# A change to a kernel

A Trainium2 kernel in raw Bass for eight cores. Each change is traced through the code before it is run; then its result is given, and at the end why.

## The inputs

The reference program's inputs, by name, type and shape, before any split over the cores:

~~~text
x: float32 [4, 256, 256]
ctx_1024: float32 [4, 256, 128]
L0_attn_Wqkv: float32 [768, 256]
L0_attn_WO: float32 [256, 256]
L0_xattn_Wq: float32 [128, 128]
L0_xattn_bq: float32 [128]
L0_xattn_Wk: float32 [128, 128]
L0_xattn_bk: float32 [128]
L0_ffn_weight: float32 [256, 256]
L0_ffn_bias: float32 [256]
L1_attn_Wq: float32 [2048, 256]
L1_attn_Wk: float32 [512, 256]
L1_attn_Wv: float32 [512, 256]
L1_attn_Wo: float32 [256, 2048]
L1_xattn_in_proj_w: float32 [256, 128]
L1_xattn_conv_w: float32 [256, 4]
L1_xattn_conv_b: float32 [256]
L1_xattn_x_proj_w: float32 [40, 256]
L1_xattn_dt_proj_w: float32 [256, 8]
L1_xattn_dt_proj_b: float32 [256]
L1_xattn_A_log: float32 [256, 16]
L1_xattn_D: float32 [256]
L1_ffn_input2: float32 [256, 256]
L1_ffn_scale: float32 []
L1_ffn_scale1: float32 []
~~~

## The kernel

This version passes the check below. Parts that the changes do not touch are left out, as marked.

~~~python
from contextlib import ExitStack
import numpy as np
import concourse.bass as bass
from concourse import mybir
P = 128
BATCH, T, D = 4, 256, 256
CORES = 8
TT = T // P
KD = D // P
C = 128
H = 16
DH0 = D // H
SPLIT = 4
PAIRS = H // 2
DH1, KVH = 128, 4
GROUP = H // KVH
DI, DS, DC, DR = 256, 16, 4, 8
EH = DI // P
SN = 4
GROUPS = DS // SN
UNITS = EH * GROUPS
ROW_B, ROW_C = 32, 64
ROWS = ROW_C + DS
LN_EPS, Q_EPS = 1e-5, 1e-8
ROUND = 1.5 * 2.0 ** 23
QB = 127.0
F8_MAX, F8_MIN_EXP = 448.0, 2.0 ** -6
F8_ROUND = 1.5 * 2.0 ** 20
F8_OVER = float(np.finfo(np.float32).max) / (F8_MAX + 16.0)
N_ROPE0 = TT * 2 * DH0
COLS = EH * (DC + DS + 3) + 2
AT_ROPE0, AT_IDENT = 0, N_ROPE0
EARLY = N_ROPE0 + P
AT_CAUSAL, AT_PICK, AT_HALF, AT_COLS = 0, P, P + TT * P, P + TT * P + TT
LATE = AT_COLS + COLS
ALU = mybir.AluOpType
ACT = mybir.ActivationFunctionType
F32, F32R, BF16, I32 = mybir.dt.float32, mybir.dt.float32r, mybir.dt.bfloat16, mybir.dt.int32
AX_X = mybir.AxisListType.X
LAG_T, LAG_V = 2, 3
WARM = {"loads": 6, "rope": 7, "drain": 2, "attn_out": 12, "quant": 28, "ffn": 20, "end": 15, "float8": 22}
HEAD_WARM = {1: 1, 2: 2, 3: 2, 4: 2, 5: 1, 6: 1, 7: 2, 8: 2, 9: 2, 10: 2, 11: 2, 12: 2, 13: 2, 14: 2, 15: 2, 16: 2, 17: 1}
AT0 = {"energy": 1, "ctx_max": 2, "ctx_exp": 3, "weights": 4, "ctx_norm": 5, "ctx_T": 6, "silu": 5, "ssm_x": 9, "ssm_dt": 11,
       "soft_in": 12, "float8": 16}
OUT_APART = [13, 15]
# ... lines 46 to 48 left out
    def __init__(self, ap, full, free, jobs):
        self.ap, self.full, self.free = ap, full, free
        self.names = [j if isinstance(j, str) else j[0] for j in jobs]
        self.drains = [1 if isinstance(j, str) else j[1] for j in jobs]
    def filled(self, job):
        return self.names.index(job) + 1
    def before(self, job):
        return sum(self.drains[:self.names.index(job)])
    def after(self, job):
        return sum(self.drains[:self.names.index(job) + 1])
class Steps:
    def __init__(self):
        self.n = 0
    def next(self):
        self.n += 1
        return self.n
def decoder_kernel(nc, dram, out):
    with ExitStack() as ctx:
        def sb(name, shape, dt=F32):
            return ctx.enter_context(nc.sbuf_tensor(name, shape, dt))
        def sem(name):
            return ctx.enter_context(nc.semaphore(name))
        def bank(name, jobs):
            ap = ctx.enter_context(nc.psum_tensor(name, [P, 512], F32))
            return Bank(ap, sem(name + "_full"), sem(name + "_free"), jobs)
# ... lines 74 to 79 left out
        half = late[:, AT_HALF:AT_COLS]
# ... lines 81 to 107 left out
        f1_scale = sb("f1_scale", [P, 2])
# ... lines 109 to 118 left out
        f1_out = sb("f1_out", [P, 4])
# ... lines 120 to 123 left out
        f8_x = turn[:, 0:3 * D].rearrange("p (c n) -> p c n", c=3)
# ... lines 125 to 166 left out
        probs1 = sb("probs1", [P, 3, TT, T])
        f8_w = probs1[:, :, :, :].rearrange("p c t n -> p c (t n)")
        conv_in = sb("conv_in", [P, EH, DC - 1 + T])
        conv = sb("conv", [P, EH, T])
        u = sb("u", [P, EH, T])
        x_dbl = sb("x_dbl", [ROWS, T])
        delta = sb("delta", [P, EH, T])
        du = sb("du", [P, EH, T])
        decay = sb("decay", [P, 2, SN, T])
        drive = sb("drive", [P, 2, SN, T])
        tap = sb("tap", [P, EH, T])
        y_part = sb("y_part", [P, 3, P])
        y_sum = sb("y_sum", [P, EH, P])
        y_half = sb("y_half", [P, EH, P])
        x4 = sb("x4", [P, TT, D])
        z, z_exp, z_sig, zy, gated, z_rows = (probs1[:, k // 2, k % 2, :].rearrange("p (e t) -> p e t", e=EH) for k in range(6))
        x5 = sb("x5", [P, D])
        xq1 = sb("xq1", [P, D], BF16)
        xq1T = sb("xq1T", [P, KD, P], BF16)
        x6 = sb("x6", [P, 1, D])
        resid = sb("resid", [P, TT, D])
        stats = sb("stats", [P, TT, 6])
        mean = sb("mean", [P, TT, 2])
        rstd = sb("rstd", [P, TT])
        root = sb("root", [P, 2, TT])
        guess = sb("guess", [P, 2, TT])
        heads0 = [[f"head{h}" for h in range(H) if h % 3 == r] for r in range(3)]
        heads1 = [[f"b_head{h}" for h in range(H) if h % 2 == r] for r in range(2)]
        work = [bank("work0", ["ctx_qk", "energy", "ctx_T", "ssm_x", "ssm_dt", ("attn_out", 0), ("ctx_out", 0),
                               "ffn", "q0", "k1", "q3", "q4", "q6"] + [f"out{h}" for h in OUT_APART] + ["ffn_c"]),
                bank("work1", ["q1", "q2", "k23", "q5", "q7", "end"])]
        sc = [bank("sc0", ["qk0"] + heads0[0] + [("attn_out", 0), ("ctx_out", 0), "ffn"] + heads1[0]),
              bank("sc1", ["qk1"] + heads0[1] + heads1[1]),
              bank("sc2", ["ssm_in", "qkT2", "qkT5"] + heads0[2] + [("wo", 0)])]
        tp = [bank("tp0", ["qkT0", "qkT3", "qkT6"] + [f"head{h}" for h in range(0, H, 2)] + ["attn_T", "x1_T", "xq_T", "x3_T", "v1_0"]
                   + [f"b_head{h}" for h in range(0, H, 2)] + [("gate_T", 0)]),
              bank("tp1", ["qkT1", "qkT4", "qkT7"] + [f"head{h}" for h in range(1, H, 2)] + ["attn_T", "x1_T", "tern_T", "xq_T", "x3_T", "v1_1"]
                   + [f"b_head{h}" for h in range(1, H, 2)] + ["xq_T_c"])]
        ov = bank("ov", ["v", ("attn", 0), "gamma", "k0"] + [f"out{h}" for h in range(H) if h not in OUT_APART])
        row_bank = [work[0], sc[0]]
        out_bank = [work[0] if h in OUT_APART else ov for h in range(H)]
        q_bank = [work[0] if f"q{p}" in work[0].names else work[1] for p in range(PAIRS)]
# ... lines 209 to 213 left out
        high0, rot0, split0, other_rows = sem("high0"), sem("rot0"), sem("split0"), sem("other_rows")
        max0, max1 = sem("max0"), sem("max1")
        xmax, xattn_ready = sem("xmax"), sem("xattn_ready")
        attn0_ready = sem("attn0_ready")
        x1_ready, x2_ready, xq0_ready, x3_ready, x4_ready = (sem(n) for n in ("x1_ready", "x2_ready", "xq0_ready", "x3_ready", "x4_ready"))
        tern_ready, a_exp, a_ready = sem("tern_ready"), sem("a_exp"), sem("a_ready")
        gamma_sums, gamma_ready, soft_added = sem("gamma_sums"), sem("gamma_ready"), sem("soft_added")
        inv1_ready, norm1 = sem("inv1_ready"), sem("norm1")
        var_ready, log_ready, guess_ready = sem("var_ready"), sem("log_ready"), sem("guess_ready")
        squares_ready = sem("squares_ready")
        time_scaled = sem("time_scaled")
        conv_ready, conv_exp, u_ready = sem("conv_ready"), sem("conv_exp"), sem("u_ready")
        soft_abs, soft_exp, soft_ln, du_ready = sem("soft_abs"), sem("soft_exp"), sem("soft_ln"), sem("du_ready")
        decay_ready, drive_ready, state_ready, state_used = (sem(n) for n in ("decay_ready", "drive_ready", "state_ready", "state_used"))
        y_summed = sem("y_summed")
        z_ready, z_exp_ready, gated_ready, x6_ready = (sem(n) for n in ("z_ready", "z_exp_ready", "gated_ready", "x6_ready"))
        xq1_ready, f1q_ready = sem("xq1_ready"), sem("f1q_ready")
        dve_step, pool_step = sem("dve_step"), sem("pool_step")
        scratch = nc.dram_tensor("rows_scratch", [2, DS * T], F32).ap()
        ROOTS = ["norm_1", "norm_2", "quant", "norm_3", "norm_4", "norm_5", "norm_6"]
        def nth_root(name):
            return ROOTS.index(name) + 1
        def flat(ap):
            return ap.rearrange("p t d -> p (t d)")
        block = ctx.enter_context(nc.Block())
        @block.sync
        def _(sp):
            def load(group, dst, src):
                sp.dma_start(dst, src).then_inc(s_w[group], 16)
            kp = "(k p) n -> p k n"
            for k in range(KD):
# ... lines 245 to 277 left out
            def mm(out_, lhsT, rhs, first, last):
                return pe.matmul(out_, lhsT, rhs, start=first, stop=last)
            def transposes(dst, blocks, idn):
                for k, blk in enumerate(blocks):
                    ins = pe.transpose(dst[:, k * P:(k + 1) * P], blk, idn)
                return ins
            def tiles_T(src):
                return [src[:, t, k * P:(k + 1) * P] for k in range(KD) for t in range(TT)]
            def wait_free(bk, job):
                if bk.before(job):
                    pe.wait_ge(bk.free, bk.before(job))
            def keep_warm(place):
                for _ in range(place if isinstance(place, int) else WARM[place]):
                    mm(work[1].ap[:, :], zeros[:, 0:P], zeros[:, :], True, True)
            def project_qk0(t):
                for k in range(KD):
                    pe.wait_ge(s_w[f"qk_{k}"], 32)
                    ins = mm(sc[t].ap[:, :], xT[:, k, t * P:(t + 1) * P], w_qk0[:, k, :], k == 0, k == KD - 1)
                ins.then_inc(sc[t].full, 1)
            def rows_out(bk, lhsT, rhs):
                for t in range(TT):
                    for k in range(KD):
                        ins = mm(bk.ap[:, t * D:(t + 1) * D], lhsT[:, k, t * P:(t + 1) * P], rhs[:, k, :],
                                 k == 0, k == KD - 1)
                return ins
            def ctx_qk():
                pe.wait_ge(s_w["ctx"], 32)
                for c in range(2):
                    ins = mm(work[0].ap[:, c * T:(c + 1) * T], w_ctx[:, c * C:(c + 1) * C], ctxT[:, :], True, True)
                ins.then_inc(work[0].full, 1)
            def ssm_in():
                for e in range(EH):
                    ins = mm(sc[2].ap[:, e * T:(e + 1) * T], w_ctx[:, 2 * C + e * P:2 * C + (e + 1) * P], ctxT[:, :], True, True)
                ins.then_inc(sc[2].full, 1)
            def energy():
                wait_free(work[0], "energy")
                for t in range(TT):
                    ins = mm(work[0].ap[:, t * T:(t + 1) * T], xqk[:, 0, t * P:(t + 1) * P], xqk[:, 1, :], True, True)
                ins.then_inc(work[0].full, 1)
            def ctx_T():
                pe.wait_ge(xattn_ready, 1)
                wait_free(work[0], "ctx_T")
                transposes(work[0].ap, tiles_T(xattn), ident).then_inc(work[0].full, 1)
            def ssm_x():
                pe.wait_ge(u_ready, 1)
                pe.wait_ge(s_w["ssm"], 32)
                wait_free(work[0], "ssm_x")
                for e in range(EH):
                    ins = mm(work[0].ap[0:ROWS, 0:T], w_x[:, e, :], u[:, e, :], e == 0, e == EH - 1)
                ins.then_inc(work[0].full, 1)
            def ssm_dt():
                wait_free(work[0], "ssm_dt")
                for e in range(EH):
                    ins = mm(work[0].ap[:, e * T:(e + 1) * T], w_dt[:, e * P:(e + 1) * P], x_dbl[0:DR, :], True, True)
                ins.then_inc(work[0].full, 1)
            def tern_T():
                pe.wait_ge(tern_ready, 1)
                wait_free(tp[1], "tern_T")
                for k in range(KD):
                    for n in range(KD):
                        ins = pe.transpose(tp[1].ap[:, 0:D].bitcast(BF16)[:, k * D + n * P:k * D + (n + 1) * P],
                                           w_tern[:, n, k * P:(k + 1) * P], ident_h[:, :])
                ins.then_inc(tp[1].full, 1)
            def gamma_rows():
                pe.wait_ge(tern_ready, 1)
                wait_free(ov, "gamma")
                for n in range(KD):
                    ins = mm(ov.ap[:, n * P:(n + 1) * P], ones[:, :], gdiag[:, n, :], True, True)
                ins.then_inc(ov.full, 1)
            def qk_transposes(p):
                bk = qkT_bank[p]
                wait_free(bk, f"qkT{p}")
                blocks = [qk_split[:, t, c, 2 * p:2 * p + 2, :, :].rearrange("p h s d -> p (h s d)")
                          for c in range(2) for t in range(TT)]
                transposes(bk.ap, blocks, ident).then_inc(bk.full, 1)
# ... lines 353 to 363 left out
            def probs_T_a(h):
                bk = tp[h % 2]
                pe.wait_ge(sc[h % 3].free, sc[h % 3].after(f"head{h}"))
                wait_free(bk, f"head{h}")
                transposes(bk.ap, [probs0[:, h % 3, k * P:(k + 1) * P] for k in range(3)], ident).then_inc(bk.full, 1)
# ... lines 369 to 380 left out
            def add_first(bk, job, src):
                wait_free(bk, job)
                mm(bk.ap[:, :], ident, flat(src[:, :, :]), True, False)
            def rows_first(job, src):
                for t, bk in enumerate(row_bank):
                    wait_free(bk, job)
                    mm(bk.ap[:, 0:D], ident, src[:, t, :], True, False)
            def rows_add(job, lhsT, rhs, alone=False):
                for t, bk in enumerate(row_bank):
                    for k in range(KD):
                        if t == 0:
                            wait_T(job, k)
                        ins = mm(bk.ap[:, 0:D], lhsT[:, k, t * P:(t + 1) * P], rhs[:, k, :], alone and k == 0, k == KD - 1)
                    ins.then_inc(bk.full, 1)
# ... lines 395 to 405 left out
            def wait_T(job, k):
                pe.wait_ge(tp[k].free, tp[k].after(job))
            def project_k(groups, bk, job):
                wait_free(bk, job)
                for j, g in enumerate(groups):
                    for k in range(KD):
                        if job == "k0":
                            wait_T("x3_T", k)
                        ins = mm(bk.ap[:, j * T:(j + 1) * T], w_k1[:, k, g * DH1:(g + 1) * DH1],
                                 x3T[:, k, :], k == 0, k == KD - 1)
                ins.then_inc(bk.full, 1)
            def project_v(t):
                wait_free(tp[t], f"v1_{t}")
                for k in range(KD):
                    ins = mm(tp[t].ap[:, :], x3T[:, k, t * P:(t + 1) * P], w_v1[:, k, :], k == 0, k == KD - 1)
                ins.then_inc(tp[t].full, 1)
            def project_q(p):
                bk = q_bank[p]
                wait_free(bk, f"q{p}")
                for j in range(2):
                    for k in range(KD):
                        ins = mm(bk.ap[:, j * T:(j + 1) * T], w_q1[:, k, (2 * p + j) * DH1:(2 * p + j + 1) * DH1],
                                 x3T[:, k, :], k == 0, k == KD - 1)
                ins.then_inc(bk.full, 1)
# ... lines 430 to 441 left out
            def probs_T_b(h):
                pe.wait_ge(norm1, h + 1)
                wait_free(tp[h % 2], f"b_head{h}")
                transposes(tp[h % 2].ap, [probs1[:, h % 3, t, k * P:(k + 1) * P] for k in range(TT) for t in range(TT)],
                           ident).then_inc(tp[h % 2].full, 1)
# ... lines 447 to 457 left out
            def attn_out_b(h):
                pe.wait_ge(out_bank[h].free, out_bank[h].after(f"out{h}"))
                for t in range(TT):
                    ins = mm(sc[2].ap[:, t * D:(t + 1) * D], attn1T[:, h, t * P:(t + 1) * P], w_o1[:, h, :], False,
                             h == H - 1 and t == TT - 1)
                if h == H - 1:
                    ins.then_inc(sc[2].full, 1)
# ... lines 465 to 569 left out
        def _(act):
            def copy(dst, src, scale=1.0):
                return nc.scalar.activation(dst, src, ACT.Copy, scale=scale)
            def drain(bk, job, dst, src=None):
                act.wait_ge(bk.full, bk.filled(job))
                copy(dst, bk.ap[:, :] if src is None else src).then_inc(bk.free, 1)
            def first_half(job, dst):
                drain(tp[0], job, dst[:, 0, :], tp[0].ap[:, 0:P].bitcast(BF16) if dst.dtype == BF16 else tp[0].ap[:, 0:T])
            def inverse_root(name, src, scale, bias, tiles=TT):
                n = nth_root(name)
                nc.scalar.activation(guess[:, 0, 0:tiles], src, ACT.Ln, scale=scale, bias=bias).then_inc(log_ready, 1)
                act.wait_ge(log_ready, n)
                nc.scalar.activation(guess[:, 1, 0:tiles], guess[:, 0, 0:tiles], ACT.Exp, scale=-0.5).then_inc(guess_ready, 1)
            def root_of_variance(name, tiles=TT):
                act.wait_ge(var_ready, sum(r != "quant" for r in ROOTS[:nth_root(name)]))
                inverse_root(name, mean[:, 0:tiles, 1], 1.0, eps[:, 0:1], tiles)
            def high_a(t):
                act.wait_ge(rot0, t + 1)
                rot = qk_rot[:, t, :].rearrange("p (c h d) -> p c h d", c=2, d=DH0)
                for c in range(2):
                    dst = qk_split[:, t, c, :, 0:2, :] if c == 0 else qk_split[:, t, c, :, 0:3:2, :]
                    src = rot[:, c, :, :].unsqueeze(2).to_broadcast([P, H, 2, DH0])
                    copy(dst.bitcast(F32R), src, DH0 ** -0.5 if c == 0 else 1.0).then_inc(high0, 1)
            def qkT_drain(p):
                bk, rows = qkT_bank[p], SPLIT * DH0
                act.wait_ge(bk.full, bk.filled(f"qkT{p}"))
                for r in range(2):
                    mine = slice(r * rows, (r + 1) * rows)
                    copy(qT0[mine, p, r, :], bk.ap[mine, 0:T])
                copy(kT0[:, p, :, :], bk.ap[:, T:2 * T].rearrange("p (t n) -> p t n", t=TT)).then_inc(bk.free, 1)
            def exp_a(h):
                act.wait_ge(max0, h + 1)
                bk = sc[h % 3]
                for t in range(TT):
                    cols_ = slice(t * P, t * P + (t + 1) * P)
                    ins = nc.scalar.activation(probs0[:, h % 3, cols_], bk.ap[:, cols_], ACT.Exp,
                                               bias=neg_max0[:, h, t:t + 1], accum_out=sums0[:, h, t:t + 1])
                ins.then_inc(bk.free, 1)
            def drain_a(h):
                drain(tp[h % 2], f"head{h}", probsT0[:, h % 3, :], tp[h % 2].ap[:, 0:3 * P])
            def weight_sums():
                act.wait_ge(s_w["ffn0"], 32)
                for n in range(KD):
                    ins = nc.scalar.activation(tern[:, n, :], w_f0[:, n, :], ACT.Abs, accum_out=gamma[:, n:n + 1])
                ins.then_inc(gamma_sums, 1)
            def ctx_bias():
                act.wait_ge(s_w["late"], 16)
                act.wait_ge(work[0].full, work[0].filled("ctx_qk"))
                for c in range(2):
                    ins = nc.scalar.activation(xqk[:, c, :], work[0].ap[:, c * T:(c + 1) * T], ACT.Identity, bias=b_x[:, c:c + 1])
                ins.then_inc(work[0].free, 1)
            def ctx_exp():
                act.wait_ge(xmax, 1)
                for t in range(TT):
                    ins = nc.scalar.activation(xattn[:, t, :], work[0].ap[:, t * T:(t + 1) * T], ACT.Exp,
                                               bias=xneg[:, t:t + 1], accum_out=xsum[:, t:t + 1])
                ins.then_inc(work[0].free, 1)
            def silu_exp(k):
                if k == 0:
                    act.wait_ge(conv_ready, 1)
                else:
                    act.wait_ge(conv_exp, k)
                dst, src = ((sig[:, 0, :, :], conv[:, :, :]), (sig[:, 1, :, :], sig[:, 0, :, :]), (sig[:, 0, :, :], sig[:, 1, :, :]))[k]
                nc.scalar.activation(dst, src, ACT.Ln if k == 1 else ACT.Exp, scale=1.0 if k == 1 else -1.0,
                                     bias=1.0 if k == 1 else 0.0).then_inc(conv_exp, 1)
            def softplus_in():
                act.wait_ge(work[0].full, work[0].filled("ssm_dt"))
                for e in range(EH):
                    ins = nc.scalar.activation(soft[:, 0, e, :], work[0].ap[:, e * T:(e + 1) * T], ACT.Identity, bias=b_dt[:, e:e + 1])
                ins.then_inc(work[0].free, 1)
            def softplus():
                act.wait_ge(soft_abs, 1)
                nc.scalar.activation(soft[:, 2, :, :], soft[:, 1, :, :], ACT.Exp, scale=-1.0).then_inc(soft_exp, 1)
                act.wait_ge(soft_exp, 1)
                nc.scalar.activation(soft[:, 3, :, :], soft[:, 2, :, :], ACT.Ln, bias=1.0).then_inc(soft_ln, 1)
            def decays(n):
                g, e = divmod(n, EH)
                if n == 0:
                    act.wait_ge(soft_added, 1)
                    act.wait_ge(a_ready, 1)
                if n >= 2:
                    act.wait_ge(state_ready, n - 1)
                for j in range(SN):
                    ins = nc.scalar.activation(decay[:, n % 2, j, 1:T], delta[:, e, 1:T], ACT.Exp,
                                               scale=a_neg[:, e, g * SN + j:g * SN + j + 1])
                ins.then_inc(decay_ready, 1)
            def exp_b(h):
                act.wait_ge(max1, h + 1)
                bk = sc[h % 2]
                if h >= 3:
                    act.wait_ge(tp[(h - 3) % 2].full, tp[(h - 3) % 2].filled(f"b_head{h - 3}"))
                for t in range(TT):
                    ins = nc.scalar.activation(probs1[:, h % 3, t, :], bk.ap[:, t * T:(t + 1) * T], ACT.Exp,
                                               bias=neg_max1[:, h, t:t + 1], accum_out=sums1[:, h, t:t + 1])
                ins.then_inc(bk.free, 1)
            def norm_b(h):
                act.wait_ge(inv1_ready, h + 1)
                for t in range(TT):
                    ins = copy(probs1[:, h % 3, t, :], probs1[:, h % 3, t, :], inv1[:, h, t:t + 1])
                ins.then_inc(norm1, 1)
            def drain_b(h):
                if h >= 2:
                    act.wait_ge(out_bank[h - 2].full, out_bank[h - 2].filled(f"out{h - 2}"))
                drain(tp[h % 2], f"b_head{h}", probsT1[:, h % 2, :, :].rearrange("p k t -> p (k t)"))
            def out_drain(h):
                drain(out_bank[h], f"out{h}", attn1T[:, h, :], out_bank[h].ap[:, 0:T])
# ... lines 676 to 679 left out
            act.wait_ge(sc[2].full, sc[2].filled("ssm_in"))
            copy(conv_in[:, :, DC - 1:], sc[2].ap[:, :].rearrange("p (e t) -> p e t", e=EH), half[:, 1:2]).then_inc(time_scaled, 1)
            drain(ov, "v", flat(v0[:, :, :]))
            ctx_bias()
            for p in range(0, 6, 2):
                qkT_drain(p)
            for s in range(H + LAG_T):
# ... lines 687 to 698 left out
                if s == AT0["weights"]:
                    weight_sums()
                    nc.scalar.activation(a_neg[:, :, :], a_log[:, :, :], ACT.Exp).then_inc(a_exp, 1)
            first_half("attn_T", attn0T)
            softplus()
# ... lines 704 to 717 left out
            decays(1)
            for s in range(H + LAG_V):
                if s < H:
                    exp_b(s)
                if s == 1:
                    for t in range(TT):
                        drain(tp[t], f"v1_{t}", v1[:, t, :])
                if 1 <= s <= H:
                    norm_b(s - 1)
                if 0 <= s - LAG_T < H:
                    drain_b(s - LAG_T)
                if 0 <= s - LAG_V:
                    out_drain(s - LAG_V)
                if s in DECAYS1:
                    decays(DECAYS1[s])
            root_of_variance("norm_4")
            act.wait_ge(z_ready, TT)
            nc.scalar.activation(z_exp[:, :, :], z[:, :, :], ACT.Exp, scale=-1.0).then_inc(z_exp_ready, 1)
            act.wait_ge(z_exp_ready, 1)
            nc.scalar.activation(z_sig[:, :, :], z_exp[:, :, :], ACT.Ln, bias=1.0).then_inc(z_exp_ready, 1)
            act.wait_ge(z_exp_ready, 2)
            nc.scalar.activation(z_exp[:, :, :], z_sig[:, :, :], ACT.Exp, scale=-1.0).then_inc(z_exp_ready, 1)
            root_of_variance("norm_5", 1)
            drain(tp[1], "xq_T_c", xq1T[:, :, :].rearrange("p k t -> p (k t)"), tp[1].ap[:, 0:P].bitcast(BF16))
            root_of_variance("norm_6", 1)
            act.wait_ge(x6_ready, 1)
            act.dma_start(out.rearrange("p (a f) -> p a f", a=1), x6[:, :, :]).then_inc(y_stored, 16)
            act.wait_ge(y_stored, 16)
        @block.vector
        def _(dve):
            steps, turns = Steps(), []
            v = nc.vector
            def second_half(job, dst):
                dve.wait_ge(tp[1].full, tp[1].filled(job))
                v.tensor_copy(dst[:, 1, :], tp[1].ap[:, 0:P].bitcast(BF16) if dst.dtype == BF16 else tp[1].ap[:, 0:T])\
                    .then_inc(tp[1].free, 1)
            def newton(name, dst, tiles=TT):
                a, g = root[:, 1, 0:tiles], guess[:, 1, 0:tiles]
                dve.wait_ge(guess_ready, nth_root(name))
                for t in range(tiles):
                    v.scalar_tensor_tensor(a[:, t:t + 1], g[:, t:t + 1], root[:, 0, t:t + 1], g[:, t:t + 1], ALU.mult, ALU.mult)\
                        .then_inc(dve_step, 1)
                    n = steps.next()
                dve.wait_ge(dve_step, n)
                v.scalar_tensor_tensor(dst, a, 1.5, g, ALU.add, ALU.mult).then_inc(dve_step, 1)
                dve.wait_ge(dve_step, steps.next())
            def norm(name, rows, dst, ready, filled=None, meanwhile=None):
                row_root(name, rows, filled, meanwhile)
                normalise(rows, dst, ready)
            def normalise(rows, dst, ready):
                for t, src in enumerate(rows):
                    v.tensor_scalar(dst[:, t, :], src, mean[:, t, 0:1], rstd[:, t:t + 1], ALU.subtract, ALU.mult).then_inc(ready, 1)
            def row_root(name, rows, filled=None, meanwhile=None):
                tiles = len(rows)
                for t, src in enumerate(rows):
                    if filled:
                        dve.wait_ge(*filled[t])
                    v.bn_stats(stats[:, t, :], src).then_inc(dve_step, 1)
                    dve.wait_ge(dve_step, steps.next())
                    ins = v.bn_aggr(mean[:, t, :], stats[:, t, :])
                    if t < tiles - 1:
                        ins.then_inc(dve_step, 1)
                        steps.next()
                ins.then_inc(var_ready, 1)
                dve.wait_ge(var_ready, sum(r != "quant" for r in ROOTS[:nth_root(name)]))
                v.tensor_scalar(root[:, 0, 0:tiles], mean[:, 0:tiles, 1], LN_EPS, -0.5, ALU.add, ALU.mult).then_inc(dve_step, 1)
                dve.wait_ge(dve_step, steps.next())
                if meanwhile:
                    meanwhile()
                newton(name, rstd[:, 0:tiles], tiles)
            def tiles_of(src):
                return [src[:, t, :] for t in range(src.shape[1])]
            def row_tiles(job):
                return [bk.ap[:, 0:D] for bk in row_bank], [(bk.full, bk.filled(job)) for bk in row_bank]
            def rows_of(bk):
                return bk.ap[:, :].rearrange("p (t d) -> p t d", t=TT)
            def rope_0(t):
# ... lines 795 to 811 left out
                dve.wait_ge(bk.free, bk.after(job))
                v.tensor_tensor(qk_rot[:, t, :], rope_a[:, t, 0, :], rope_a[:, t, 1, :], ALU.add).then_inc(rot0, 1)
            def low_0(t):
                rot = qk_rot[:, t, :].rearrange("p (c h d) -> p c h d", c=2, d=DH0)
# ... lines 816 to 847 left out
            def ctx_max():
                dve.wait_ge(work[0].full, work[0].filled("energy"))
                v.tensor_reduce(xneg[:, :], rows_of(work[0]), AX_X, ALU.max, negate=True).then_inc(xmax, 1)
            def ctx_norm():
                dve.wait_ge(work[0].free, work[0].after("energy"))
# ... lines 853 to 860 left out
            def own_time():
                dve.wait_ge(time_scaled, 1)
                late_half = conv_in[:, :, DC - 1 + P:]
                v.scalar_tensor_tensor(late_half, sc[2].ap[:, :].rearrange("p (e t) -> p e t", e=EH)[:, :, 0:P], half[:, 0:1],
                                       late_half, ALU.mult, ALU.add).then_inc(sc[2].free, 1)
            def softplus_abs():
                dve.wait_ge(work[0].free, work[0].after("ssm_dt"))
                v.tensor_scalar(flat(soft[:, 1, :, :]).bitcast(I32), flat(soft[:, 0, :, :]).bitcast(I32), 0x7FFFFFFF, None,
                                ALU.bitwise_and).then_inc(soft_abs, 1)
            def scan(n):
                dve.wait_ge(decay_ready, n + 1)
                dve.wait_ge(drive_ready, n + 1)
                v.tensor_tensor_scan(flat(drive[:, n % 2, :, :]), flat(decay[:, n % 2, :, :]),
                                     flat(drive[:, n % 2, :, :]), 0.0, ALU.mult, ALU.add).then_inc(state_ready, 1)
            def skip_y():
                dve.wait_ge(y_summed, 1)
                for e in range(EH):
                    ins = v.scalar_tensor_tensor(y_half[:, e, :], u[:, e, P:], d_skip[:, e:e + 1], y_sum[:, e, :],
                                                 ALU.mult, ALU.add)
                    if e == 0:
                        ins.then_inc(dve_step, 1)
                        steps.next()
                return ins
            def own_rows():
                own_half(z_rows, rows_of(sc[2])).then_inc(dve_step, 1)
                dve.wait_ge(dve_step, steps.next())
            def own_half(dst, src):
                v.tensor_scalar(dst[:, :, :], src[:, :, 0:P], half[:, 0:1], None, ALU.mult).then_inc(dve_step, 1)
                dve.wait_ge(dve_step, steps.next())
                return v.scalar_tensor_tensor(dst[:, :, :], src[:, :, P:2 * P], half[:, 1:2], dst[:, :, :], ALU.mult, ALU.add)
            def quant_0():
                dve.wait_ge(x2_ready, TT)
                v.tensor_reduce(f0[:, 1, :], x2[:, :, :], AX_X, ALU.max, apply_absolute_value=True).then_inc(dve_step, 1)
                steps.next()
                dve.wait_ge(squares_ready, 1)
                v.tensor_scalar(root[:, 0, :], f0[:, 0, :], -0.5 / D, -0.5 * Q_EPS, ALU.mult, ALU.add).then_inc(dve_step, 1)
                dve.wait_ge(dve_step, steps.next())
                newton("quant", f0[:, 4, :])
                v.tensor_tensor(f0[:, 5, :], f0[:, 1, :], f0[:, 4, :], ALU.mult).then_inc(dve_step, 1)
                dve.wait_ge(dve_step, steps.next())
                v.tensor_scalar(f0[:, 7, :], f0[:, 5, :], 1.0 / QB, Q_EPS, ALU.mult, ALU.add).then_inc(dve_step, 1)
                k = steps.next()
                v.tensor_scalar(f0[:, 6, :], f0[:, 5, :], 1.0 / QB, None, ALU.mult).then_inc(dve_step, 1)
                steps.next()
                dve.wait_ge(dve_step, k)
                v.reciprocal(f0[:, 3, :], f0[:, 7, :]).then_inc(dve_step, 1)
                dve.wait_ge(dve_step, steps.next())
                for t in range(TT):
                    v.tensor_scalar(xn0[:, t, :], x2[:, t, :], f0[:, 4, t:t + 1], f0[:, 3, t:t + 1],
                                    ALU.mult, ALU.mult).then_inc(dve_step, 1)
                    steps.next()
                scaled = steps.n
                for t in range(TT):
                    dve.wait_ge(dve_step, scaled - TT + 1 + t)
                    v.tensor_scalar(xr0[:, t, :], xn0[:, t, :], ROUND, ROUND, ALU.add, ALU.subtract).then_inc(dve_step, 1)
                    steps.next()
                rounded = steps.n
                for t in range(TT):
                    dve.wait_ge(dve_step, rounded - TT + 1 + t)
                    v.tensor_scalar(xq0[:, t, :], xr0[:, t, :], QB, -QB, ALU.min, ALU.max).then_inc(xq0_ready, 1)
            def gamma_drain():
                drain(ov, "gamma", gamma_row[:, :], ov.ap[:, 0:D])
            def residual_3():
                for t, bk in enumerate(row_bank):
                    dve.wait_ge(bk.full, bk.filled("ffn"))
                    v.tensor_tensor(xn0[:, t, :], bk.ap[:, 0:D], gamma_row[:, :], ALU.mult).then_inc(bk.free, 1)
                for t, bk in enumerate(row_bank):
                    dve.wait_ge(bk.free, bk.after("ffn"))
                    v.scalar_tensor_tensor(resid[:, t, :], xn0[:, t, :], f0[:, 6, t:t + 1], x2b[:, t, :],
                                           ALU.mult, ALU.add).then_inc(dve_step, 1)
                    n = steps.next()
                dve.wait_ge(dve_step, n)
            def weight_scales():
                dve.wait_ge(gamma_sums, 1)
                v.tensor_scalar(gamma[:, 0:KD], gamma[:, 0:KD], 1.0 / D, None, ALU.mult).then_inc(dve_step, 1)
                dve.wait_ge(dve_step, steps.next())
                v.tensor_scalar(gamma[:, KD:], gamma[:, 0:KD], Q_EPS, None, ALU.add).then_inc(dve_step, 1)
                dve.wait_ge(dve_step, steps.next())
                v.reciprocal(gamma[:, KD:], gamma[:, KD:]).then_inc(gamma_ready, 1)
            def drain(bk, job, dst, src):
                dve.wait_ge(bk.full, bk.filled(job))
                v.tensor_copy(dst, src).then_inc(bk.free, 1)
            def qkT_drain(p):
                bk, rows = qkT_bank[p], SPLIT * DH0
                dve.wait_ge(bk.full, bk.filled(f"qkT{p}"))
                for r in range(2):
                    mine = slice(r * rows, (r + 1) * rows)
                    v.tensor_copy(qT0[mine, p, r, :], bk.ap[mine, 0:T]).then_inc(dve_step, 1)
                    steps.next()
                v.tensor_copy(kT0[:, p, :, :], bk.ap[:, T:2 * T].rearrange("p (t n) -> p t n", t=TT)).then_inc(bk.free, 1)
            def float8(dst, src, scale, tmp, done, steps_from=0, steps_to=7, parts=1):
                width = src.shape[1] // parts
                for k in range(steps_from, steps_to):
                    for c in range(parts):
                        cut = slice(c * width, (c + 1) * width)
                        t0, t1, t2 = (tmp[:, j, cut] for j in range(3))
                        if k:
                            dve.wait_ge(dve_step, steps.n - (parts - 1 if k < 6 else parts - 1 - c))
                        if k == 0:
                            ins = v.tensor_scalar(t0, src[:, cut], scale, None, ALU.mult)
                        elif k == 1:
                            ins = v.tensor_scalar(t1.bitcast(I32), t0.bitcast(I32), 0x7F800000, None, ALU.bitwise_and)
                        elif k == 2:
                            ins = v.tensor_scalar(t2, t1, F8_MIN_EXP, F8_ROUND, ALU.max, ALU.mult)
                        elif k == 3:
                            ins = v.tensor_tensor(t1, t0, t2, ALU.add)
                        elif k == 4:
                            ins = v.tensor_tensor(t0, t1, t2, ALU.subtract)
                        elif k == 5:
                            ins = v.tensor_scalar(t1, t0, F8_OVER, 0.0, ALU.mult, ALU.mult)
                        else:
                            ins = v.tensor_tensor(dst[:, cut], t0, t1, ALU.add)
                        if k < 6:
                            ins.then_inc(dve_step, 1)
                            steps.next()
                        else:
                            ins.then_inc(done, 1)
            def float8_weights(steps_from, steps_to):
                float8(flat(w_f1q[:, :, :]), flat(w_f1[:, :, :]), f1_scale[:, 1:2], f8_w, f1q_ready, steps_from, steps_to)
            def float8_scales():
                dve.wait_ge(s_w["ffn1"], 48)
                v.reciprocal(f1_out[:, 0:2], f1_scale[:, :]).then_inc(dve_step, 1)
                dve.wait_ge(dve_step, steps.next())
                v.tensor_tensor(f1_out[:, 2:3], f1_out[:, 0:1], f1_out[:, 1:2], ALU.mult).then_inc(dve_step, 1)
                steps.next()
            def rope_bank(bk, job, n, tab, dst):
                dve.wait_ge(bk.full, bk.filled(job))
                if turns:
                    dve.wait_ge(*turns[-1])
                lower = DH1 // 2
                src = bk.ap[:, 0:n * T].rearrange("p (j t) -> p j t", j=n)
                crossed = rope_b[:, 0:n * T].rearrange("p (j t) -> p j t", j=n)
                def table(c, rows):
                    return rope1[rows, c, :].unsqueeze(1).to_broadcast([rows.stop - rows.start, n, T])
                for lo in (0, lower):
                    rows, other = slice(lo, lo + lower), slice(lower - lo, P - lo)
                    v.tensor_tensor(crossed[rows], src[other], table(tab + 1, rows), ALU.mult).then_inc(dve_step, 1)
                    k = steps.next()
                dve.wait_ge(dve_step, k)
                v.tensor_tensor(src, src, table(tab, slice(0, P)), ALU.mult).then_inc(dve_step, 1)
                dve.wait_ge(dve_step, steps.next())
                v.tensor_tensor(dst, src, crossed, ALU.add).then_inc(bk.free, 1)
                turns.append((bk.free, bk.after(job)))
            def rope_k(groups):
                bk, job = k_bank[groups[0]]
                rope_bank(bk, job, len(groups), 2, kT1[:, groups[0]:groups[-1] + 1, :])
            def rope_q(p):
                if p >= 2:
                    h = 2 * (p - 2) + 1
                    dve.wait_ge(sc[h % 2].full, sc[h % 2].filled(f"b_head{h}"))
                rope_bank(q_bank[p], f"q{p}", 2, 0, qT1[:, p % 2, :, :])
            def max_b(h):
                bk = sc[h % 2]
                dve.wait_ge(bk.full, bk.filled(f"b_head{h}"))
                v.tensor_reduce(neg_max1[:, h, :], rows_of(bk), AX_X, ALU.max, negate=True).then_inc(max1, 1)
            def inverse_b(h):
                dve.wait_ge(sc[h % 2].free, sc[h % 2].after(f"b_head{h}"))
                v.reciprocal(inv1[:, h, :], sums1[:, h, :]).then_inc(inv1_ready, 1)
# ... lines 1019 to 1072 left out
            quant_0()
            v.tensor_tensor(x2b[:, :, :], x2[:, :, :], f0_bias[:, :].unsqueeze(1).to_broadcast([P, TT, D]), ALU.add).then_inc(dve_step, 1)
            x2b_step = steps.next()
            second_half("xq_T", xq0T)
# ... lines 1077 to 1088 left out
                if s < H:
                    max_b(s)
                if s >= 1:
                    inverse_b(s - 1)
                if s == 1:
                    rope_k([1])
                if s == 5:
                    rope_k([2, 3])
                if s % 2 == 0 and 2 <= s and s // 2 + 1 < PAIRS:
                    rope_q(s // 2 + 1)
                if s in SCANS1:
                    scan(SCANS1[s])
            skip_y().then_inc(dve_step, 1)
            y_step = steps.next()
            dve.wait_ge(sc[2].full, sc[2].filled("wo"))
            row_root("norm_4", tiles_of(rows_of(sc[2])), meanwhile=own_rows)
            normalise(tiles_of(z_rows), z, z_ready)
            normalise(tiles_of(rows_of(sc[2])), x4, x4_ready)
            dve.wait_ge(z_ready, TT)
            dve.wait_ge(dve_step, y_step)
            v.tensor_tensor(zy[:, :, :], z[:, :, :], y_half[:, :, :], ALU.mult).then_inc(dve_step, 1)
            dve.wait_ge(dve_step, steps.next())
            dve.wait_ge(z_exp_ready, 3)
            v.tensor_tensor(flat(gated[:, :, :]), flat(zy[:, :, :]), flat(z_exp[:, :, :]), ALU.mult).then_inc(gated_ready, 1)
            dve.wait_ge(tp[0].full, tp[0].filled("gate_T"))
            norm("norm_5", [tp[0].ap[:, 0:D]], x5[:, :].unsqueeze(1), dve_step)
            dve.wait_ge(dve_step, steps.next())
            float8(xq1[:, :], x5[:, :], f1_scale[:, 0:1], f8_x, xq1_ready, parts=KD)
            dve.wait_ge(work[0].full, work[0].filled("ffn_c"))
            v.scalar_tensor_tensor(resid[:, 0, :], work[0].ap[:, 0:D], f1_out[:, 2:3], x5[:, :], ALU.mult, ALU.add).then_inc(dve_step, 1)
            dve.wait_ge(dve_step, steps.next())
            norm("norm_6", [resid[:, 0, :]], x6, x6_ready)
        @block.gpsimd
        def _(pool):
            steps = Steps()
            g = nc.gpsimd
            def low_keys():
                pool.wait_ge(high0, 2)
                for s in range(2):
                    ins = g.tensor_tensor(qk_split[:, 0, 1, :, 2 * s + 1, :].bitcast(F32R),
                                          qk_rot[:, 0, D:].rearrange("p (h d) -> p h d", d=DH0),
                                          qk_split[:, 0, 1, :, 0, :], ALU.subtract)
                    if s == 0:
                        ins.then_inc(pool_step, 1)
                        steps.next()
                ins.then_inc(split0, 1)
            def conv_0():
                pool.wait_ge(s_w["late"], 16)
                pool.wait_ge(sc[2].free, sc[2].after("ssm_in"))
                for j in range(DC):
                    for e in range(EH):
                        src = conv_in[:, e, j:j + T]
                        if j == 0:
                            g.tensor_scalar(conv[:, e, :], src, w_conv[:, e, 0:1], b_conv[:, e:e + 1], ALU.mult, ALU.add).then_inc(pool_step, 1)
                        else:
                            g.tensor_scalar(tap[:, e, :], src, w_conv[:, e, j:j + 1], None, ALU.mult).then_inc(pool_step, 1)
                        n = steps.next()
                    if j:
# ... lines 1147 to 1153 left out
            def silu_u():
                pool.wait_ge(conv_exp, 3)
                g.tensor_tensor(flat(u[:, :, :]), flat(conv[:, :, :]), flat(sig[:, 0, :, :]), ALU.mult).then_inc(u_ready, 1)
            def ternary():
                pool.wait_ge(gamma_ready, 1)
                for n in range(KD):
                    g.tensor_scalar(tern[:, n, :], w_f0[:, n, :], gamma[:, KD + n:KD + n + 1], None, ALU.mult).then_inc(pool_step, 1)
                    steps.next()
                    g.tensor_scalar(gdiag[:, n, :], ident, gamma[:, n:n + 1], None, ALU.mult).then_inc(pool_step, 1)
                    k = steps.next()
                pool.wait_ge(pool_step, k)
                g.tensor_scalar(flat(tern[:, :, :]), flat(tern[:, :, :]), ROUND, ROUND, ALU.add, ALU.subtract).then_inc(pool_step, 1)
                pool.wait_ge(pool_step, steps.next())
                g.tensor_scalar(flat(w_tern[:, :, :]), flat(tern[:, :, :]), 1.0, -1.0, ALU.min, ALU.max).then_inc(tern_ready, 1)
                pool.wait_ge(a_exp, 1)
                g.tensor_scalar(flat(a_neg[:, :, :]), flat(a_neg[:, :, :]), -1.0, None, ALU.mult).then_inc(a_ready, 1)
            def softplus_sum():
                x_, e_rest, e_, ln_ = (flat(soft[:, k, :, :]) for k in range(4))
                pool.wait_ge(soft_exp, 1)
                g.tensor_scalar(e_rest, e_, 1.0, 1.0, ALU.add, ALU.subtract).then_inc(pool_step, 1)
                pool.wait_ge(pool_step, steps.next())
                pool.wait_ge(soft_ln, 1)
                g.tensor_tensor(e_rest, e_, e_rest, ALU.subtract).then_inc(pool_step, 1)
                pool.wait_ge(pool_step, steps.next())
                g.tensor_tensor(e_rest, ln_, e_rest, ALU.add).then_inc(pool_step, 1)
                steps.next()
                g.tensor_scalar(e_, x_, 0.0, None, ALU.max).then_inc(pool_step, 1)
                pool.wait_ge(pool_step, steps.next())
                g.tensor_tensor(flat(delta[:, :, :]), e_, e_rest, ALU.add).then_inc(soft_added, 1)
                g.tensor_scalar(tap[:, :, 0:P], u[:, :, 0:P], half[:, 1:2], None, ALU.mult).then_inc(pool_step, 1)
                n = steps.next()
                pool.wait_ge(soft_added, 1)
# ... lines 1186 to 1198 left out
            def read_out(n):
# ... lines 1200 to 1203 left out
                pool.wait_ge(pool_step, steps.next())
                g.tensor_tensor(y_part[:, 0:2, :], st[:, 0:2, :], st[:, 2:4, :], ALU.add).then_inc(state_used, 1)
                pool.wait_ge(state_used, n + 1)
                dst = y_sum[:, e, :] if k == 0 else y_part[:, 2, :]
# ... lines 1208 to 1240 left out
    scale = np.float32(DH1 ** -0.5)
# ... lines 1242 to 1245 left out
def kernel(**inputs):
# ... lines 1247 to 1251 left out
    rows = np.concatenate([np.arange(DR), np.arange(ROW_B, ROW_B + DS), np.arange(ROW_C, ROW_C + DS)])
# ... lines 1253 to 1269 left out
    for core in range(CORES):
# ... lines 1271 to 1277 left out
    dram = {n[3:]: nc.dram_tensor(n, a.shape, _mybir.dt.from_np(a.dtype), kind="ExternalInput").ap() for n, a in feeds[0].items()}
    out = nc.dram_tensor("out_0", (P, D), F32, kind="ExternalOutput").ap()
# ... lines 1280 to 1283 left out
~~~

## The check

Each version is built for the chip and then run in the instruction-level simulator with its race detector on. The run must end, and the outputs must be finite and agree with the reference within bounds. A version can fail by a data race, a semaphore race, a deadlock, NaN or inf, wrong values, a read of memory that it has not written, or a refusal by the build. The simulator fills memory that was never written with NaN and refuses most reads of bytes that still belong to an earlier tile.

## Change 1, to the kernel above

~~~diff
--- before.py
+++ after.py
@@ -179,7 +179,7 @@
         y_sum = sb("y_sum", [P, EH, P])
         y_half = sb("y_half", [P, EH, P])
         x4 = sb("x4", [P, TT, D])
-        z, z_exp, z_sig, zy, gated, z_rows = (probs1[:, k // 2, k % 2, :].rearrange("p (e t) -> p e t", e=EH) for k in range(6))
+        z_exp, z_sig, zy, gated, z_rows = (probs1[:, k // 2, k % 2, :].rearrange("p (e t) -> p e t", e=EH) for k in range(5))
         x5 = sb("x5", [P, D])
         xq1 = sb("xq1", [P, D], BF16)
         xq1T = sb("xq1T", [P, KD, P], BF16)
@@ -190,6 +190,8 @@
         rstd = sb("rstd", [P, TT])
         root = sb("root", [P, 2, TT])
         guess = sb("guess", [P, 2, TT])
+        neg_rstd = sb("neg_rstd", [P, TT])
+        over = sb("over", [P, 3])
         heads0 = [[f"head{h}" for h in range(H) if h % 3 == r] for r in range(3)]
         heads1 = [[f"b_head{h}" for h in range(H) if h % 2 == r] for r in range(2)]
         work = [bank("work0", ["ctx_qk", "energy", "ctx_T", "ssm_x", "ssm_dt", ("attn_out", 0), ("ctx_out", 0),
@@ -226,7 +228,8 @@
         soft_abs, soft_exp, soft_ln, du_ready = sem("soft_abs"), sem("soft_exp"), sem("soft_ln"), sem("du_ready")
         decay_ready, drive_ready, state_ready, state_used = (sem(n) for n in ("decay_ready", "drive_ready", "state_ready", "state_used"))
         y_summed = sem("y_summed")
-        z_ready, z_exp_ready, gated_ready, x6_ready = (sem(n) for n in ("z_ready", "z_exp_ready", "gated_ready", "x6_ready"))
+        neg_rstd_ready, z_exp_ready, gated_ready, x6_ready = (
+            sem(n) for n in ("neg_rstd_ready", "z_exp_ready", "gated_ready", "x6_ready"))
         xq1_ready, f1q_ready = sem("xq1_ready"), sem("f1q_ready")
         dve_step, pool_step = sem("dve_step"), sem("pool_step")
         scratch = nc.dram_tensor("rows_scratch", [2, DS * T], F32).ap()
@@ -731,8 +734,10 @@
                 if s in DECAYS1:
                     decays(DECAYS1[s])
             root_of_variance("norm_4")
-            act.wait_ge(z_ready, TT)
-            nc.scalar.activation(z_exp[:, :, :], z[:, :, :], ACT.Exp, scale=-1.0).then_inc(z_exp_ready, 1)
+            act.wait_ge(neg_rstd_ready, 1)
+            for e in range(EH):
+                ins = nc.scalar.activation(z_exp[:, e, :], z_rows[:, e, :], ACT.Exp, scale=neg_rstd[:, e:e + 1])
+            ins.then_inc(z_exp_ready, 1)
             act.wait_ge(z_exp_ready, 1)
             nc.scalar.activation(z_sig[:, :, :], z_exp[:, :, :], ACT.Ln, bias=1.0).then_inc(z_exp_ready, 1)
             act.wait_ge(z_exp_ready, 2)
@@ -881,13 +886,29 @@
                         ins.then_inc(dve_step, 1)
                         steps.next()
                 return ins
-            def own_rows():
-                own_half(z_rows, rows_of(sc[2])).then_inc(dve_step, 1)
-                dve.wait_ge(dve_step, steps.next())
-            def own_half(dst, src):
-                v.tensor_scalar(dst[:, :, :], src[:, :, 0:P], half[:, 0:1], None, ALU.mult).then_inc(dve_step, 1)
-                dve.wait_ge(dve_step, steps.next())
-                return v.scalar_tensor_tensor(dst[:, :, :], src[:, :, P:2 * P], half[:, 1:2], dst[:, :, :], ALU.mult, ALU.add)
+            def own_centered():
+                src = rows_of(sc[2])
+                for e in range(EH):
+                    v.tensor_scalar(z_rows[:, e, :], src[:, e, 0:P], half[:, 0:1], mean[:, e, 0:1],
+                                    ALU.mult, ALU.subtract).then_inc(dve_step, 1)
+                    n = steps.next()
+                dve.wait_ge(dve_step, n)
+                v.scalar_tensor_tensor(z_rows[:, :, :], src[:, :, P:2 * P], half[:, 1:2], z_rows[:, :, :],
+                                       ALU.mult, ALU.add).then_inc(dve_step, 1)
+                steps.next()
+            def gate(y_step):
+                rows = tiles_of(rows_of(sc[2]))
+                row_root("norm_4", rows, meanwhile=own_centered)
+                v.tensor_scalar(neg_rstd[:, :], rstd[:, :], -1.0, None, ALU.mult).then_inc(neg_rstd_ready, 1)
+                normalise(rows, x4, x4_ready)
+                dve.wait_ge(dve_step, y_step)
+                for e in range(EH):
+                    v.scalar_tensor_tensor(zy[:, e, :], z_rows[:, e, :], rstd[:, e:e + 1], y_half[:, e, :],
+                                           ALU.mult, ALU.mult).then_inc(dve_step, 1)
+                    steps.next()
+                dve.wait_ge(dve_step, steps.n)
+                dve.wait_ge(z_exp_ready, 3)
+                v.tensor_tensor(flat(gated[:, :, :]), flat(zy[:, :, :]), flat(z_exp[:, :, :]), ALU.mult).then_inc(gated_ready, 1)
             def quant_0():
                 dve.wait_ge(x2_ready, TT)
                 v.tensor_reduce(f0[:, 1, :], x2[:, :, :], AX_X, ALU.max, apply_absolute_value=True).then_inc(dve_step, 1)
@@ -975,6 +996,37 @@
                             steps.next()
                         else:
                             ins.then_inc(done, 1)
+            def float8_rows(dst, src, scale, tmp, ready):
+                width = src.shape[1] // KD
+                for k in range(5):
+                    for c in range(KD):
+                        cut = slice(c * width, (c + 1) * width)
+                        t0, t1, t2 = (tmp[:, j, cut] for j in range(3))
+                        if k:
+                            dve.wait_ge(dve_step, steps.n - (KD - 1 if k < 4 else KD - 1 - c))
+                        if k == 0:
+                            ins = v.tensor_scalar(t0, src[:, cut], scale, None, ALU.mult)
+                        elif k == 1:
+                            ins = v.tensor_scalar(t1.bitcast(I32), t0.bitcast(I32), 0x7F800000, None, ALU.bitwise_and)
+                        elif k == 2:
+                            ins = v.tensor_scalar(t2, t1, F8_MIN_EXP, F8_ROUND, ALU.max, ALU.mult)
+                        elif k == 3:
+                            ins = v.tensor_tensor(t1, t0, t2, ALU.add)
+                        else:
+                            ins = v.tensor_tensor(dst[:, cut], t1, t2, ALU.subtract)
+                        if k < 4:
+                            ins.then_inc(dve_step, 1)
+                            steps.next()
+                        else:
+                            ins.then_inc(ready, 1)
+            def float8_overflow(rows, ready):
+                dve.wait_ge(ready, KD)
+                v.tensor_reduce(over[:, 0:1], rows, AX_X, ALU.max, apply_absolute_value=True).then_inc(dve_step, 1)
+                dve.wait_ge(dve_step, steps.next())
+                v.tensor_scalar(over[:, 1:2], over[:, 0:1], F8_OVER, 0.0, ALU.mult, ALU.mult).then_inc(dve_step, 1)
+                dve.wait_ge(dve_step, steps.next())
+                v.tensor_tensor(over[:, 2:3], over[:, 1:2], f1_out[:, 2:3], ALU.add).then_inc(dve_step, 1)
+                dve.wait_ge(dve_step, steps.next())
             def float8_weights(steps_from, steps_to):
                 float8(flat(w_f1q[:, :, :]), flat(w_f1[:, :, :]), f1_scale[:, 1:2], f8_w, f1q_ready, steps_from, steps_to)
             def float8_scales():
@@ -1101,21 +1153,14 @@
             skip_y().then_inc(dve_step, 1)
             y_step = steps.next()
             dve.wait_ge(sc[2].full, sc[2].filled("wo"))
-            row_root("norm_4", tiles_of(rows_of(sc[2])), meanwhile=own_rows)
-            normalise(tiles_of(z_rows), z, z_ready)
-            normalise(tiles_of(rows_of(sc[2])), x4, x4_ready)
-            dve.wait_ge(z_ready, TT)
-            dve.wait_ge(dve_step, y_step)
-            v.tensor_tensor(zy[:, :, :], z[:, :, :], y_half[:, :, :], ALU.mult).then_inc(dve_step, 1)
-            dve.wait_ge(dve_step, steps.next())
-            dve.wait_ge(z_exp_ready, 3)
-            v.tensor_tensor(flat(gated[:, :, :]), flat(zy[:, :, :]), flat(z_exp[:, :, :]), ALU.mult).then_inc(gated_ready, 1)
+            gate(y_step)
             dve.wait_ge(tp[0].full, tp[0].filled("gate_T"))
             norm("norm_5", [tp[0].ap[:, 0:D]], x5[:, :].unsqueeze(1), dve_step)
             dve.wait_ge(dve_step, steps.next())
-            float8(xq1[:, :], x5[:, :], f1_scale[:, 0:1], f8_x, xq1_ready, parts=KD)
+            float8_rows(xq1[:, :], x5[:, :], f1_scale[:, 0:1], f8_x, xq1_ready)
+            float8_overflow(xq1[:, :], xq1_ready)
             dve.wait_ge(work[0].full, work[0].filled("ffn_c"))
-            v.scalar_tensor_tensor(resid[:, 0, :], work[0].ap[:, 0:D], f1_out[:, 2:3], x5[:, :], ALU.mult, ALU.add).then_inc(dve_step, 1)
+            v.scalar_tensor_tensor(resid[:, 0, :], work[0].ap[:, 0:D], over[:, 2:3], x5[:, :], ALU.mult, ALU.add).then_inc(dve_step, 1)
             dve.wait_ge(dve_step, steps.next())
             norm("norm_6", [resid[:, 0, :]], x6, x6_ready)
         @block.gpsimd
~~~

### Trace

1. Hunks in order.
 - The `probs1` views drop `z` and move down one: `z_exp`, `z_sig`, `zy`, `gated`, `z_rows` are now k = 0..4.
 - New SBUF: `neg_rstd` [P,2] and `over` [P,3], 20 bytes of data a partition.
 - Semaphore `z_ready` becomes `neg_rstd_ready`.
 - ACT: `z_exp` comes from two activations on `z_rows[:, e, :]`, with `neg_rstd[:, e:e+1]` as scale.
 - DVE: `own_rows` and `own_half` give way to `own_centered` and `gate`.
 - DVE: new `float8_rows` (5 steps) and `float8_overflow`.
 - Tail: `gate(y_step)`, the new float8 calls, and `over[:, 2:3]` as the scalar of the last residual.

2. Algebra of the gate. Before: z = (h0·a + h1·b − mean)·rstd, with a and b the two column halves of one row tile. Now `own_centered` writes h0·a − mean[e], then adds h1·b. The product with rstd moves into `zy`, and into the Exp as −rstd. `EH` = `TT` = 2, so e indexes the same tile as the `mean` and `rstd` columns. The Exp gives exp(−rstd·z_rows) = exp(−z), as before. Values agree up to rounding.

3. Is `mean` complete when `own_centered` reads it? In `row_root`, tile 0's `bn_aggr` increments `dve_step`; tile 1's `bn_stats` increments it next and is waited for, so that count includes the aggregate. Tile 1's `bn_aggr` increments `var_ready`, which is waited for before `root` is computed; `meanwhile()` comes later still. Both columns are complete.

4. Counts in `own_centered`, from a base s. The e = 0 and e = 1 `tensor_scalar` give s+1 and s+2, n = s+2, waited. The `scalar_tensor_tensor` then reads and rewrites `z_rows` in place and gives s+3 with no immediate wait. `newton` next issues two increments, s+4 and s+5, and waits for s+5. Every `dve_step` increment so far must have arrived for that value, so s+3 is included. The final Newton instruction, s+6, is also waited for. The Trainium skill warns that DVE's DRAIN does not make a same-engine read after write safe; here each such read has a semaphore wait in front.

5. `neg_rstd`: `v.tensor_scalar(neg_rstd[:, :], rstd[:, :], -1.0, None, ALU.mult)` follows the wait on s+6, so `rstd` is ready. Its increment lets ACT through at 1. Does that cover `z_rows` for ACT? The write is s+3, waited for by DVE before it issued this instruction, so yes. The semaphore has one increment and one wait, so no other increment can meet that wait.

6. ACT side. The two Exps write `z_exp` e = 0 and e = 1, and only the second increments `z_exp_ready`. The Ln waits for 1 and reads both halves. Could the first half be late? The skill's account of ScalarE is a strict FIFO queue, and the second Exp's completion increment follows the first in it. The printed `exp_b`/`norm_b` pair has the same dependence through `bk.free`. The Ln raises the count to 2, and the last Exp overwrites `z_exp` after that wait and raises it to 3. DVE waits for 3 before `gated`. Nothing is short by one.

7. Moved views against the old contents of `probs1`. `z_rows` (k = 4) is `probs1[:, 2, 0, :]`, slot of head 14; `zy` and `gated` lie in slot 1 (head 13); `z_exp` and `z_sig` in slot 0 (head 15). PE transposes were the last readers. DVE first waits on `sc[2].full` for "wo", incremented by the matmul of `attn_out_b(15)`, later on PE than all those transposes and gated by `out_bank[15].free`. ACT has passed `drain_b(15)`, which waits on the `tp` full count of head 15, and also `neg_rstd_ready`. No old reader overlaps a new writer. The five views are disjoint.

8. Deadlock around the gate? ACT gives `guess_ready` for norm_4 before it waits on `neg_rstd_ready`; DVE needs that `guess_ready` first, then increments. ACT runs to `z_exp_ready` 3 without waiting on DVE again, and DVE waits for 3 only afterwards. No cycle.

9. `zy`: `y_step` is waited for before it, which covers `y_half`. Two increments, `dve_step` waited to `steps.n`, so both halves are finished before `gated`. Later norm_5 rewrites `mean[:, 0]` and `rstd[:, 0:1]`; the `zy` readers of `rstd` are waited for, and the `x4` normalise was issued earlier in DVE's queue. ACT's read of `mean` for norm_4 ended before its `guess_ready`, and its later scale is `neg_rstd`, not `rstd`. Those columns are free.

10. `float8_rows`, width 128, base n. Step k = 0 gives n+1, n+2. k = 1: c = 0 waits (n+2)−1 = n+1; c = 1 waits n+2. k = 2: waits n+3, n+4. k = 3: waits n+5, n+6, the `t2` writes. k = 4 makes no more `dve_step` increments: waits n+8−1 = n+7 and n+8, the `t1` writes. Each matches its producer. `xq1_ready` rises by 2, as with `parts=KD` before, so PE's count is unaltered. The bf16 result holds a value rounded to four significant bits, exact in bf16.

11. Overflow. The former NaN step was added per element; now the row maximum of |xq1| times `F8_OVER` times 0 is added to the output scale. Up to 448 the product stays finite and contributes 0, so `over[:, 2:3]` equals `f1_out[:, 2:3]`. For an overflowing row the output would be NaN as before. `float8_overflow` waits for `xq1_ready` ≥ 2, then each of its three instructions is waited for before the next read. `f1_out` was written earlier on DVE under older `dve_step` counts. All of `over` is written before use.

12. Operand legality. The PSUM operand in `own_centered` is one per instruction, with `z_rows` in SBUF. The two pointer scalars `half` and `mean` should both be fp32; `late`'s allocation is left out, but its `half` already served as a scalar beside fp32 data. SBUF inputs span all partitions, so start quadrants agree. The `tensor_reduce` of [P,256] into [P,1] is along the free axis. Space growth is tiny.

13. Left-out lines include much of PE and Pool; whether any still names `z_ready` or `z` cannot be seen, and no printed line does. `x4_ready` still receives two increments.

14. Weighing: no printed line yields a fault. The riskiest new access is ACT's read of `z_rows`, whose last write has no immediate wait; `newton`'s `dve.wait_ge(dve_step, n)`, ahead of the `neg_rstd_ready` increment, closes it. The forecast is that the version passes.

Verdict before the run: it passes the check (chance of passing: 90 in 100).

### Result

The version passed the check. It also gave the right result on a Trainium2 chip.

## Why change 1 passed

A near version failed with a data race:

~~~text
PsumBankConflict: PSUM bank conflict (core 0): Activation READ(sc2) and the earlier DVE READ(sc2) both use PSUM bank 4, partitions 0-31, and nothing orders them: the earlier instruction is DVE instruction #240 and engine Activation is only synchronized with DVE instructions through #237.
Prior Instruction I-1871 : DVE BNStats wait:S[sc2_full]>=9 out=[dt.float32@stats_set:[[12, 128], [1, 6]]] in=[dt.float32@sc2_set:[[512, 128], [1, 256]]]  update:S[dve_step]++1
[cut]
~~~

From that version to this one (the hunks that bear on the fault; 2 others are left out):

~~~diff
--- before.py
+++ after.py
@@ -734,8 +734,4 @@
                 if s in DECAYS1:
                     decays(DECAYS1[s])
-            act.wait_ge(sc[2].full, sc[2].filled("wo"))
-            for k, dst in enumerate((z_rows, z_other)):
-                copy(dst[:, :, :], sc[2].ap[:, :].rearrange("p (e t) -> p e t", e=EH)[:, :, k * P:(k + 1) * P],
-                     half[:, k:k + 1]).then_inc(z_halves, 1)
             root_of_variance("norm_4")
             act.wait_ge(neg_rstd_ready, 1)
@@ -892,9 +888,13 @@
                 return ins
             def own_centered():
-                dve.wait_ge(z_halves, 2)
+                src = rows_of(sc[2])
                 for e in range(EH):
-                    v.scalar_tensor_tensor(z_rows[:, e, :], z_rows[:, e, :], mean[:, e, 0:1], z_other[:, e, :],
-                                           ALU.subtract, ALU.add).then_inc(dve_step, 1)
-                    steps.next()
+                    v.tensor_scalar(z_rows[:, e, :], src[:, e, 0:P], half[:, 0:1], mean[:, e, 0:1],
+                                    ALU.mult, ALU.subtract).then_inc(dve_step, 1)
+                    n = steps.next()
+                dve.wait_ge(dve_step, n)
+                v.scalar_tensor_tensor(z_rows[:, :, :], src[:, :, P:2 * P], half[:, 1:2], z_rows[:, :, :],
+                                       ALU.mult, ALU.add).then_inc(dve_step, 1)
+                steps.next()
             def gate(y_step):
                 rows = tiles_of(rows_of(sc[2]))
~~~

The place most easily broken is bank `sc2` after `wo`. `row_root("norm_4", rows, meanwhile=own_centered)` reads it with `bn_stats`, and the two own-row halves are cut from the same bank.

In this version every printed read of `sc[2]` after "wo" is on DVE. `src = rows_of(sc[2])` feeds the `tensor_scalar` and `scalar_tensor_tensor` of `own_centered`. For the gate ACT takes its data only from SBUF: `mean`, then `z_rows` with `neg_rstd` behind `act.wait_ge(neg_rstd_ready, 1)`. With DVE alone on the bank there is no second engine to collide with. The kernel before the change had the same protection in `own_rows`, also on DVE.

The near version let ACT copy both halves from `sc[2].ap` after `act.wait_ge(sc[2].full, sc[2].filled("wo"))`. DVE's `BNStats` waits for that same count, `sc2_full` ≥ 9, so that wait orders neither engine after the other. The message names that pair: an Activation READ and DVE instruction #240, with Activation synchronised only through #237. `z_halves` orders `own_centered` after the copies, but not the copies against `bn_stats`.

The deciding rule is in the message and in the Trainium skill's PSUM page: two engines on one bank and quadrant collide, reads against reads included. That page reports ScalarE-read with VectorE-read raising the error on trn2; no run of the near version on a chip is shown.

The trace in hindsight. The forecast was right. Steps 4 and 5 decided the `z_rows` handover: increments s+1 to s+6, with s+3 covered by `newton`'s wait for s+5 before `neg_rstd_ready` rises. Step 10's waits, n+1 to n+8, recount correctly.

The trace never asked whether ACT and DVE share bank `sc2` after "wo", the risk that broke the near version. Step 12 looked at PSUM only as an operand count, so that risk was left unclosed.

Step 13 rested on left-out lines; the run settles that no hidden line needed the removed `z` or `z_ready`. Step 12's fp32 `half` was inferred from earlier use.

To carry over. When a change moves work on a PSUM tile between ACT and DVE, list every read of that bank on both engines, reads against reads included, and check that a semaphore orders the two; a shared wait for the bank being full does not.
